# A change to a kernel

A Trainium2 kernel in raw Bass for eight cores. Each change is traced through the code before it is run; then its result is given, and at the end why.

## The inputs

From the reference program:

~~~python
kernel_name = 'mk_recurrent_d1_jaxref_1024_d7847b'
def setup_inputs(seed: int = 0):
    np.random.seed(seed)
    _w = jnp.asarray
    def _L0_attn_setup():
        import jax, jax.numpy as jnp
        import numpy as np
        D_MODEL, D_STATE, EXPAND = (1024, 64, 2)
        D_INNER = EXPAND * D_MODEL
        BATCH, SEQ = (4, 2048)
        def _scan_recurrence(a, b):
            def combine(e1, e2):
                a1, b1 = e1
                a2, b2 = e2
                return (a1 * a2, a2 * b1 + b2)
            _, h = jax.lax.associative_scan(combine, (a, b), axis=1)
            return h
        key = jax.random.key(seed)
        ks = jax.random.split(key, 7)
        s = lambda *d: 1.0 / np.sqrt(d[0])
        x = jax.random.normal(ks[0], (BATCH, SEQ, D_MODEL), dtype=jnp.float32)
        W_in = jax.random.normal(ks[1], (D_MODEL, 2 * D_INNER), dtype=jnp.float32) * s(D_MODEL)
        W_xp = jax.random.normal(ks[2], (D_INNER, 2 * D_STATE + 1), dtype=jnp.float32) * s(D_INNER)
        W_B = jax.random.normal(ks[3], (D_STATE, D_INNER), dtype=jnp.float32) * s(D_STATE)
        W_C = jax.random.normal(ks[4], (D_STATE, D_INNER), dtype=jnp.float32) * s(D_STATE)
        W_out = jax.random.normal(ks[5], (D_INNER, D_MODEL), dtype=jnp.float32) * s(D_INNER)
        D = jnp.ones((D_INNER,), dtype=jnp.float32)
        A_log = jnp.asarray(np.log(0.01), dtype=jnp.float32)
        return {'x': x, 'W_in': W_in, 'W_xp': W_xp, 'W_B': W_B, 'W_C': W_C, 'W_out': W_out, 'D': D, 'A_log': A_log}
    _L0_attn_in = _L0_attn_setup()
    def _L0_ffn_setup():
        import jax, jax.numpy as jnp
        import numpy as np
        TOP_K = 2
        key = jax.random.key(seed)
        ks = jax.random.split(key, 7)
        B_, S, D, F, E, R = (2, 2048, 1024, 4096, 4, 4)
        x = jax.random.normal(ks[0], (B_, S, D), dtype=jnp.float32)
        Wg = jax.random.normal(ks[1], (E, D), dtype=jnp.float32) * (1.0 / np.sqrt(D))
        bg = jnp.zeros((E,), dtype=jnp.float32)
        Wi = jax.random.normal(ks[2], (F, D), dtype=jnp.float32) * (1.0 / np.sqrt(D))
        Wo = jax.random.normal(ks[3], (D, F), dtype=jnp.float32) * (1.0 / np.sqrt(F))
        A = jax.random.normal(ks[4], (E, R, D), dtype=jnp.float32) * (1.0 / np.sqrt(D))
        Bm = jax.random.normal(ks[5], (E, F, R), dtype=jnp.float32) * 0.01
        return {'x': x, 'Wg': Wg, 'bg': bg, 'Wi': Wi, 'Wo': Wo, 'A': A, 'B': Bm}
    _L0_ffn_in = _L0_ffn_setup()
    _d = {
        "L0_attn_x": _L0_attn_in["x"],
        "L0_attn_W_in": _L0_attn_in["W_in"],
        "L0_attn_W_xp": _L0_attn_in["W_xp"],
        "L0_attn_W_B": _L0_attn_in["W_B"],
        "L0_attn_W_C": _L0_attn_in["W_C"],
        "L0_attn_W_out": _L0_attn_in["W_out"],
        "L0_attn_D": _L0_attn_in["D"],
        "L0_attn_A_log": _L0_attn_in["A_log"],
        "L0_ffn_Wg": _L0_ffn_in["Wg"],
        "L0_ffn_bg": _L0_ffn_in["bg"],
        "L0_ffn_Wi": _L0_ffn_in["Wi"],
        "L0_ffn_Wo": _L0_ffn_in["Wo"],
        "L0_ffn_A": _L0_ffn_in["A"],
        "L0_ffn_B": _L0_ffn_in["B"],
    }
    _x0 = _d["L0_attn_x"]
    _d["L0_attn_x"] = jax.random.normal(jax.random.fold_in(jax.random.key(seed), 1), (8, 4096, 1024), dtype=_x0.dtype)
    del _x0
    return _d
~~~

## The kernel

This version passes the check below. Parts that the changes do not touch are left out, as marked.

~~~python
import contextlib
import numpy as np
import ml_dtypes
import concourse.bass as bass
import concourse.mybir as mybir
from concourse.bass_utils import run_bass_kernel_spmd
F32 = mybir.dt.float32
BF16 = mybir.dt.bfloat16
AF = mybir.ActivationFunctionType
ALU = mybir.AluOpType
AX = mybir.AxisListType
S = 4096
DM = 1024
DI = 2048
DS = 64
FF = 4096
NE = 4
KC = DM // 128
MC = DI // 128
T = 512
NT = S // T
NB = T // 128
NG = 8
SET_EXP_LN = 6
SET_SILU = 18
AT_L2 = 4
AT_TR = (12, 20)
AT_LOW = 25
AT_GATE = 29
AT_SPREAD = 10
AT_FOLD = 12
AT_BC0 = 12
def build_program():
    nc = bass.Bass("TRN2", target_bir_lowering=False, dynamic_dma_scratch_size=8192)
    bfnp = ml_dtypes.bfloat16
    def din(name, shape):
        return nc.dram_tensor(name, shape, F32, kind="ExternalInput").ap()
    x_d = din("x", [S, DM])
    wi_d = din("wi", [NG * 2, 128, KC * 256])
    wo_d = din("wo", [16, 128, 4 * 512])
    win_d = din("w_in", [MC, 128, 2 * KC * 128])
    wout_d = din("w_out", [4, 128, 4 * DM])
    wbc_d = din("w_bc", [128, DI])
    wint_d = din("w_int", [KC, 128, MC * 128])
    wxp_d = din("w_xp", [128, MC * 129])
    apad_d = din("a_pad", [128, KC * 128])
    bstk_d = din("b_stk", [128, NG * 128])
    bg_d = din("bg", [128, NE])
    dcol_d = din("dcol", [128, MC])
    alog_d = din("a_log", [128, 1])
    out_d = nc.dram_tensor("out", [S, DM], F32, kind="ExternalOutput").ap()
    xnT_d = nc.dram_tensor("xnT", [NT, 128, KC * T], BF16, kind="Internal").ap()
    g_d = nc.dram_tensor("g", [S, DM], BF16, kind="Internal").ap()
    idb_d = nc.inline_tensor(np.eye(128, dtype=bfnp), name="c_idb").ap()
    sel = np.zeros((128, NE), np.float32)
    sel[16:16 + NE] = np.eye(NE)
    sel_d = nc.inline_tensor(sel, name="c_sel").ap()
    rank_d = nc.inline_tensor(np.tile(np.arange(NE, 0, -1, dtype=np.float32), (128, NB)), name="c_rank").ap()
    def load_act_set(e, setid):
        e.add_instruction(mybir.InstLoadActFuncSet(
            name=nc.get_next_instruction_name(), act_func_set_id=setid, ins=[], outs=[]))
    es = contextlib.ExitStack()
    with es:
        def sem(name):
            return es.enter_context(nc.semaphore(name))
        idb = es.enter_context(nc.sbuf_tensor("idb", [128, 128], BF16))
        selt = es.enter_context(nc.sbuf_tensor("selt", [128, NE], F32))
        rank = es.enter_context(nc.sbuf_tensor("rank", [128, NB * NE], F32))
        bgr = es.enter_context(nc.sbuf_tensor("bgr", [128, NE], F32))
        dcol = es.enter_context(nc.sbuf_tensor("dcol_s", [128, MC], F32))
        alog = es.enter_context(nc.sbuf_tensor("alog", [128, 1], F32))
        nacol = es.enter_context(nc.sbuf_tensor("nacol", [128, 1], F32))
        epsc = es.enter_context(nc.sbuf_tensor("epsc", [128, 1], F32))
        hcar = es.enter_context(nc.sbuf_tensor("hcar", [128, MC], F32))
        stat = [es.enter_context(nc.sbuf_tensor(f"stat{i}", [128, 12], F32)) for i in range(2)]
        mv = es.enter_context(nc.sbuf_tensor("mv", [128, 2 * NB], F32))
        lnv = es.enter_context(nc.sbuf_tensor("lnv", [128, NB], F32))
        rstd = es.enter_context(nc.sbuf_tensor("rstd", [128, NB], F32))
        def small(name, n):
            return es.enter_context(nc.sbuf_tensor(name, [128, n], F32))
# ... lines 81 to 84 left out
        arena = es.enter_context(nc.sbuf_tensor("arena", [128, 219168], mybir.dt.uint8))
        base = nc.sbuf_base - 219168
        top = [base]
        def region(n):
            at = top[0]
            top[0] += n
            return at
        def at(name, n, dt, addr):
            return nc.alloc_sbuf_tensor_at(name, [128, n], dt, offset=addr)
        r_wi, r_wo0, r_wo1, r_h = region(65536), region(32768), region(32768), region(32768)
        r_xnt, r_x, r_xn, r_mx = region(8192), region(8192), region(4128), region(4096)
        r_r1, r_v2, r_g = region(4096), region(4096), region(4096)
        r_ba, r_low, r_l, r_w, r_ex = region(4096), region(2048), region(2048), region(2048), region(8192)
        assert top[0] - base <= 219168, top[0] - base
        Wi = at("Wi", 32768, BF16, r_wi)
        Wo = at("Wo", 32768, BF16, r_wo0)
        h = at("h", FF // 128 * T, BF16, r_h)
        xnT = at("xnT_s", KC * T, BF16, r_xnt)
        xb = [at(f"xb{i}", DM, F32, r_x + 4096 * i) for i in range(2)]
        xh = [at(f"xh{i}", DM, F32, r_h + 4096 * i) for i in range(NB)]
        xnb = [at(f"xnb{i}", DM, BF16, r_xn + 2048 * i) for i in range(2)]
        m1x, mdx, w1x, w2x = (at(n, NB * 128, BF16, r_mx + 1024 * i)
                              for i, n in enumerate(("m1x", "mdx", "w1x", "w2x")))
        r1 = [at(f"r1_{i}", 1024, BF16, r_r1 + 2048 * i) for i in range(2)]
        v2 = [at(f"v2_{i}", 1024, BF16, r_v2 + 2048 * i) for i in range(2)]
        gout = at("gout", NB * 512, BF16, r_g)
        Bstk = at("Bstk", NG * 128, BF16, r_ba)
        Apad = at("Apad", KC * 128, BF16, r_ba + 2048)
        lowsb = at("lowsb", T, F32, r_low)
        L1 = at("L1", T, BF16, r_l)
        LD = at("LD", T, BF16, r_l + 1024)
# ... lines 116 to 120 left out
        WproD = at("WproD", KC * 128, BF16, r_mx + 2048)
        W_in = at("W_in", 32768, BF16, r_wi)
        W_out = at("W_out", 16384, BF16, r_wo0)
        ybf = [at(f"ybf{i}", MC * T, BF16, r_wo1 + 16384 * i) for i in range(2)]
# ... lines 125 to 128 left out
        szs = [at(f"szs{i}", T, BF16, r_h + 28672 + 1024 * i) for i in range(4)]
        xo = [at(f"xo{i}", DM, F32, a) for i, a in enumerate((r_x, r_x + 4096, r_mx, r_xnt))]
        bx = [at(f"bx{i}", T, F32, r_r1 + 2048 * i) for i in range(2)]
        hb = [at(f"hb{i}", T, F32, r_v2 + 2048 * i) for i in range(2)]
        t1 = [at(f"t1_{i}", T, F32, r_g + 2048 * i) for i in range(2)]
        WBC = at("WBC", DI, BF16, r_ba)
        arep = [at("arep0", T, F32, r_low), at("arep1", T, F32, r_l)]
        bcr = [at(f"bcr{i}", T, BF16, r_w + 1024 * i) for i in range(2)]
        rl = at("rl", T, F32, r_ex)
        la = at("la", T, F32, r_ex + 2048)
        gi = [at(f"gi{i}", DM, BF16, a) for i, a in enumerate((r_ex + 4096, r_ex + 6144, r_xnt + 4096, r_xnt + 6144))]
        tmp = [at("tmp0", T, F32, r_xn), at("tmp1", T, F32, r_xn + 2048)]
        PS = es.enter_context(nc.psum_tensor("ps", [128, 4096], F32))
        def bank(i):
            return PS[:, 512 * i:512 * (i + 1)]
# ... lines 144 to 150 left out
        s_x = [sem("s_x0"), sem("s_x1")]
        s_eps = sem("s_eps")
        s_zero = sem("s_zero")
        s_st = sem("s_st")
        s_mv = sem("s_mv")
        s_ln = sem("s_ln")
        s_rs = sem("s_rs")
        s_xn = sem("s_xn")
        s_tr = sem("s_tr")
        s_xt = sem("s_xt")
        s_xst = sem("s_xst")
        s_low = sem("s_low")
        s_lsb = sem("s_lsb")
        s_gt = sem("s_gt")
        s_gc = sem("s_gc")
        s_dif = sem("s_dif")
        s_m2 = sem("s_m2")
        s_ex = sem("s_ex")
        s_mx = sem("s_mx")
# ... lines 170 to 172 left out
        s_tile = sem("s_tile")
        s_upq = sem("s_upq")
        s_r1 = sem("s_r1")
        s_v1 = sem("s_v1")
# ... lines 177 to 208 left out
        s_gi = [sem(f"s_gi{i}") for i in range(4)]
        s_os = [sem(f"s_os{i}") for i in range(4)]
        def place(m):
            return m % 2 if m < NB * NT - 2 else m - (NB * NT - 2) + 2
        with nc.Block() as blk:
            @blk.sync
            def _(sp):
                def load_x(n):
                    sp.dma_start(out=xb[n % 2][:], in_=x_d[n * 128:(n + 1) * 128, :]).then_inc(s_x[n % 2], 16)
                for n in range(NB):
                    sp.dma_start(out=xh[n][:], in_=x_d[n * 128:(n + 1) * 128, :]).then_inc(s_xh[n], 16)
                sp.dma_start(out=idb[:], in_=idb_d).then_inc(s_id, 16)
                for dst, src in ((selt, sel_d), (rank, rank_d), (bgr, bg_d), (dcol, dcol_d), (alog, alog_d)):
                    sp.dma_start(out=dst[:], in_=src).then_inc(s_cst, 16)
                for t in range(NT):
                    sp.wait_ge(s_xt, NB * (t + 1))
                    sp.dma_start(out=xnT_d[t], in_=xnT[:]).then_inc(s_xst, 16)
                    if t + 1 < NT:
                        for b in range(NB):
                            n = NB * (t + 1) + b
                            if n - 2 >= NB:
                                sp.wait_ge(s_xn, n - 1)
                            load_x(n)
                    if t == NT - 1:
                        sp.wait_ge(s_xst, 16 * NT)
                        sp.wait_ge(s_upq, NG * NT)
                        sp.dma_start(out=xnTB[0][:], in_=xnT_d[0]).then_inc(s_xl[0], 16)
                    for half in range(2):
                        sp.wait_ge(s_g, 8 * t + 4 * half + 4)
                        sp.dma_start(out=g_d[t * T:(t + 1) * T, half * 512:(half + 1) * 512]
                                     .rearrange("(b p) d -> p b d", p=128),
                                     in_=gout.rearrange("p (b d) -> p b d", d=512)).then_inc(s_gst, 16)
                def load_xg(m):
                    i = place(m)
                    sp.dma_start(out=xo[i][:], in_=x_d[m * 128:(m + 1) * 128, :]).then_inc(s_xo[i], 16)
                    sp.dma_start(out=gi[i][:], in_=g_d[m * 128:(m + 1) * 128, :]).then_inc(s_gi[i], 16)
                def store(m):
                    i = place(m)
                    sp.wait_ge(s_ox, 2 * m + 2)
                    sp.dma_start(out=out_d[m * 128:(m + 1) * 128, :], in_=xo[i][:]).then_inc(s_os[i], 16)
                sp.wait_ge(s_gst, 16 * 2 * NT)
                sp.wait_ge(s_dn, 8 * NT)
                sp.dma_start(out=xnTB[1][:], in_=xnT_d[1]).then_inc(s_xl[1], 16)
                sp.wait_ge(s_fold, KC)
                load_xg(0)
                load_xg(1)
                for t in range(1, NT):
                    if t + 1 < NT:
                        sp.wait_ge(s_xz, 2 * MC * t)
                        sp.dma_start(out=xnTB[(t + 1) % 2][:], in_=xnT_d[t + 1]).then_inc(s_xl[(t + 1) % 2], 16)
                    for b in range(NB):
                        m = NB * (t - 1) + b
                        store(m)
                        sp.wait_ge(s_os[m % 2], 16 * (m // 2 + 1))
                        load_xg(m + 2)
                    if t == NT - 1:
                        sp.wait_ge(s_xz, 2 * MC * t)
                        sp.wait_ge(s_dlm, NT)
                        load_xg(NB * NT - 2)
                        load_xg(NB * NT - 1)
                for m in range(NB * (NT - 1), NB * NT):
                    store(m)
                sp.wait_ge(s_os[0], 16 * (NB * NT // 2 - 1))
                sp.wait_ge(s_os[1], 16 * (NB * NT // 2 - 1))
                sp.wait_ge(s_os[2], 16)
                sp.wait_ge(s_os[3], 16)
            @blk.gpsimd
            def _(pool):
                def load_wi(i):
                    pool.dma_start(out=Wi[:, i * 2048:(i + 1) * 2048], in_=wi_d[i]).then_inc(s_wi[i], 16)
                for n in range(NB - 1):
                    pool.wait_ge(s_xh[n], 16)
                pool.dma_start(out=Apad[:], in_=apad_d).then_inc(s_ap, 16)
                load_wi(0)
                load_wi(1)
                pool.dma_start(out=Bstk[:], in_=bstk_d).then_inc(s_bst, 16)
                for i in range(2, 16):
                    load_wi(i)
                for i in range(16):
                    pool.dma_start(out=Wo[:, i * 2048:(i + 1) * 2048], in_=wo_d[i]).then_inc(s_wo[i], 16)
                def load_wint(kc):
                    pool.dma_start(out=winT[kc % 2][:], in_=wint_d[kc]).then_inc(s_wit[kc % 2], 16)
                pool.wait_ge(s_tr, NB * NT)
                pool.dma_start(out=Wxp[:], in_=wxp_d).then_inc(s_wxp, 16)
                pool.wait_ge(s_xn, NB * NT)
                load_wint(0)
                load_wint(1)
                for mc in range(MC):
                    if mc % 2 == 0:
                        pool.wait_ge(s_upq, NG * (NT - 1) + mc // 2 + 1)
                    if mc == MC - 2:
                        pool.wait_ge(s_xl[0], 16)
                    pool.dma_start(out=W_in[:, mc * 2048:(mc + 1) * 2048], in_=win_d[mc]).then_inc(s_wi[mc], 16)
                pool.wait_ge(s_tile, 9 * NT)
                pool.dma_start(out=WBC[:], in_=wbc_d).then_inc(s_wbc, 16)
                for kc in range(2, KC):
                    pool.wait_ge(s_fold, kc - 1)
                    load_wint(kc)
                pool.wait_ge(s_dn, 8 * (NT - 1) + 4)
                for i in range(4):
                    pool.dma_start(out=W_out[:, i * 4096:(i + 1) * 4096], in_=wout_d[i]).then_inc(s_wo[i], 16)
                def softplus(t):
                    pool.wait_ge(s_dl, 4 * t + 4)
                    pool.tensor_tensor(rl[:], rl[:], la[:], op=ALU.add).then_inc(s_spl, 1)
                softplus(0)
                for t in range(NT):
                    for mc in range(MC):
                        n = MC * t + mc
                        if t + 1 < NT:
                            pool.wait_ge(s_hs, n + 1)
                            pool.tensor_copy(hcar[:, mc:mc + 1], hb[n % 2][:, T - 1:T]).then_inc(s_hc, 1)
                        if mc == 9 and t + 1 < NT:
                            softplus(t + 1)
            @blk.tensor
            def _(pe):
                def transposes(n, bk):
                    pe.wait_ge(s_xn, n + 1)
                    pb = bank(bk).bitcast(BF16)
                    for kc in range(KC):
                        mm = pe.transpose(pb[:, kc * 128:(kc + 1) * 128], xnb[n % 2][:, kc * 128:(kc + 1) * 128],
                                          idb[:])
                    mm.then_inc(s_tr, 1)
                def low(t, bk):
                    pe.wait_ge(s_xt, NB * (t + 1))
                    for kc in range(KC):
                        mm = pe.matmul(bank(bk), Apad[:, kc * 128:(kc + 1) * 128], xnT[:, kc * T:(kc + 1) * T],
                                       start=(kc == 0), stop=(kc == KC - 1))
                    mm.then_inc(s_low, 1)
                def gates(t, bk):
                    pe.wait_ge(s_lsb, t + 1)
                    for b in range(NB):
                        mm = pe.matmul(bank(bk)[:, b * NE:(b + 1) * NE], lowsb[:, b * 128:(b + 1) * 128], selt[:],
                                       start=True, stop=True)
                    mm.then_inc(s_gt, 1)
                def spread(t, bks):
                    pe.wait_ge(s_mx, 10 * (t + 1))
                    for src, bk in zip((m1x, mdx, w1x, w2x), bks):
                        for b in range(NB):
                            mm = pe.matmul(bank(bk)[:, b * 128:(b + 1) * 128], src[:, b * 128:(b + 1) * 128], idb[:],
                                           start=True, stop=True)
                        mm.then_inc(s_sp, 1)
                def rank_pass(g, src, opens):
                    for q in range(4):
                        mm = pe.matmul(bank(4 * (g % 2) + q), Bstk[32 * q:32 * q + 32, g * 128:(g + 1) * 128],
                                       src[32 * q:32 * q + 32, :], start=(q in opens), stop=(q not in opens),
                                       tile_position=(32 * q, 0), skip_group_check=True)
                    return mm
                def base(t, g, q, opens):
                    if t == 0 and q % 2 == 0:
                        pe.wait_ge(s_wi[2 * g + q // 2], 16)
                    for kc in range(KC):
                        c = (2 * g + q // 2) * 2048 + kc * 256 + (q % 2) * 128
                        mm = pe.matmul(bank(4 * (g % 2) + q), Wi[:, c:c + 128], xnT[:, kc * T:(kc + 1) * T],
                                       start=(opens and kc == 0), stop=(kc == KC - 1), skip_group_check=True)
                    return mm
                def section(t, g):
                    if g > 0:
                        pe.wait_ge(s_r1, 16 * t + 2 * g)
                        mm = rank_pass(g - 1, LD, ())
                    if g < NG:
                        mm = rank_pass(g, L1, () if t == 0 and g == 0 else (2, 3))
                    mm.then_inc(s_tile, 1)
                def up(t):
                    for g in range(NG):
# ... lines 373 to 386 left out
                        if t == 0 and g == 0:
                            base(t, g, 2, True)
                            base(t, g, 3, True).then_inc(s_upq, 1)
                            spread(0, (4, 5, 6, 7))
                            pe.wait_ge(s_l, 2)
                            pe.wait_ge(s_bst, 16)
                            section(t, g)
                        else:
                            section(t, g)
                            base(t, g, 2, False)
                            base(t, g, 3, False).then_inc(s_upq, 1)
                def fold(kc):
                    if kc == 0:
                        pe.wait_ge(s_wxp, 16)
                    pe.wait_ge(s_wit[kc % 2], 16 * (kc // 2 + 1))
                    if kc >= 4:
                        pe.wait_ge(s_fcp, 2 * (kc - 3))
                    for i in range(MC):
                        mm = pe.matmul(bank(4 + kc % 4)[:, 0:129], winT[kc % 2][:, i * 128:(i + 1) * 128],
                                       Wxp[:, i * 129:(i + 1) * 129], start=(i == 0), stop=(i == MC - 1))
                    mm.then_inc(s_fold, 1)
                def raw_bc(t):
                    pe.wait_ge(s_xl[t % 2], 16 * (t // 2 + 1))
                    for kc in range(KC):
                        mm = pe.matmul(bank(0), WproBC[:, kc * 128:(kc + 1) * 128], xnTB[t % 2][:, kc * T:(kc + 1) * T],
                                       start=(kc == 0), stop=(kc == KC - 1))
                    mm.then_inc(s_bcm, 1)
                    for kc in range(KC):
                        mm = pe.matmul(bank(1), WproD[:, kc * 128:(kc + 1) * 128], xnTB[t % 2][:, kc * T:(kc + 1) * T],
                                       start=(kc == 0), stop=(kc == KC - 1))
                    mm.then_inc(s_dlm, 1)
                def down(t):
                    last = t == NT - 1
                    for half in range(2):
                        if half == 0:
                            pe.wait_ge(s_v2, 16 * t + 14)
                        else:
                            if last:
                                pe.wait_ge(s_fcp, 2 * KC)
                            else:
                                pe.wait_ge(s_lsb, t + 2)
                                pe.wait_ge(s_gc, 15 * (t + 1) + 1)
                        for fc in range(32):
                            if half == 0:
                                if fc == AT_L2:
                                    section(t, NG)
                                if not last:
                                    if fc == AT_TR[0]:
                                        pe.wait_ge(s_v2, 16 * t + 16)
                                        transposes(NB * (t + 1), 4)
                                        transposes(NB * (t + 1) + 1, 5)
                                    if fc == AT_TR[1]:
                                        transposes(NB * (t + 1) + 2, 6)
                                        transposes(NB * (t + 1) + 3, 7)
                                    if fc == AT_LOW:
                                        low(t + 1, 4)
                                    if fc == AT_GATE:
                                        gates(t + 1, 5)
                                elif fc >= AT_FOLD and fc % 2 == 0 and (fc - AT_FOLD) // 2 < KC:
                                    if fc == AT_FOLD:
                                        pe.wait_ge(s_v2, 16 * t + 16)
                                    fold((fc - AT_FOLD) // 2)
                                if fc % 2 == 0:
                                    pe.wait_ge(s_h, 16 * t + fc // 2 + 1)
                            else:
                                if fc == AT_SPREAD and not last:
                                    pe.wait_ge(s_g, 8 * t + 4)
                                    spread(t + 1, (0, 1, 2, 3))
                                if fc == AT_BC0 and last:
                                    pe.wait_ge(s_g, 8 * t + 4)
                                    raw_bc(0)
                            if t == 0 and fc % 4 == 0:
                                pe.wait_ge(s_wo[8 * half + fc // 4], 16)
                            for b in range(NB):
                                mm = pe.matmul(bank(4 * half + b), h[:, fc * T + b * 128:fc * T + (b + 1) * 128],
                                               Wo[:, (32 * half + fc) * 512:(32 * half + fc + 1) * 512],
                                               start=(fc == 0), stop=(fc == 31), skip_group_check=True)
                                if fc == 31:
                                    mm.then_inc(s_dn, 1)
                pe.wait_ge(s_id, 16)
# ... lines 467 to 506 left out
                def out_pass(t, u, mc, bk):
                    b, half = u // 2, u % 2
                    return pe.matmul(bank(bk), ybf[t % 2][:, mc * T + b * 128:mc * T + (b + 1) * 128],
                                     W_out[:, mc * DM + half * 512:mc * DM + (half + 1) * 512],
                                     start=(mc == 0), stop=(mc == MC - 1))
                def out_unit(t, u, bk):
                    for mc in range(MC):
                        if u == 0:
                            pe.wait_ge(s_y, MC * t + mc + 1)
                        if t == 0 and u == 0 and mc % 4 == 0:
                            pe.wait_ge(s_wo[mc // 4], 32)
                        mm = out_pass(t, u, mc, bk)
                    mm.then_inc(s_ou, 1)
# ... lines 520 to 547 left out
            def _(dve):
                def stats(n):
                    if n < NB:
                        dve.wait_ge(s_xh[n], 16)
                    else:
                        dve.wait_ge(s_x[n % 2], 16 * ((n - NB) // 2 + 1))
                    src = xh[n] if n < NB else xb[n % 2]
                    for i in range(2):
                        dve.bn_stats(stat[n % 2][:, 6 * i:6 * i + 6], src[:, 512 * i:512 * i + 512]
                                     ).then_inc(s_st, 1)
                    dve.wait_ge(s_st, 2 * n + 2)
                    b = n % NB
                    dve.bn_aggr(mv[:, 2 * b:2 * b + 2], stat[n % 2][:]).then_inc(s_mv, 1)
                def norm(n):
                    dve.wait_ge(s_rs, n + 1)
                    if n >= 2:
                        dve.wait_ge(s_tr, n - 1)
                    src = xh[n] if n < NB else xb[n % 2]
                    dve.tensor_scalar(xnb[n % 2][:], src[:], mv[:, 2 * (n % NB):2 * (n % NB) + 1],
                                      rstd[:, n % NB:n % NB + 1],
                                      op0=ALU.subtract, op1=ALU.mult).then_inc(s_xn, 1)
                gc = [0]
                def chain(inst):
                    gc[0] += 1
                    inst.then_inc(s_gc, 1)
                    dve.wait_ge(s_gc, gc[0])
                def v(t):
                    return t.rearrange("p (b e) -> p b e", e=NE)
                def wide(t):
                    return t[:].unsqueeze(2).broadcast_to([128, NB, NE])
                def gate(t, bk):
                    dve.wait_ge(s_gt, t + 1)
                    if t == 0:
                        dve.wait_ge(s_cst, 16 * 5)
                    chain(dve.tensor_tensor(v(lg), v(bank(bk)[:, 0:NB * NE]),
                                            bgr[:].unsqueeze(1).broadcast_to([128, NB, NE]), op=ALU.add))
                    chain(dve.reduce_max(m1[:].unsqueeze(2), v(lg), axis=AX.X))
                    dve.tensor_tensor(v(dif), v(lg), wide(m1), op=ALU.subtract).then_inc(s_dif, 1)
                    dve.wait_ge(s_dif, t + 1)
                    chain(dve.tensor_scalar(raw[:], dif[:], 0.0, None, op0=ALU.is_ge))
                    chain(dve.tensor_tensor(key[:], raw[:], rank[:], op=ALU.mult))
                    chain(dve.reduce_max(k1[:].unsqueeze(2), v(key), axis=AX.X))
                    chain(dve.tensor_tensor(v(msk1), v(key), wide(k1), op=ALU.is_ge))
                    chain(dve.scalar_tensor_tensor(dif2[:], msk1[:], -1e30, dif[:], op0=ALU.mult, op1=ALU.add))
                    dve.reduce_max(m2[:].unsqueeze(2), v(dif2), axis=AX.X).then_inc(s_m2, 1)
                    dve.wait_ge(s_m2, t + 1)
                    chain(dve.tensor_tensor(v(raw), v(dif2), wide(m2), op=ALU.is_ge))
                    chain(dve.tensor_tensor(key[:], raw[:], rank[:], op=ALU.mult))
                    chain(dve.reduce_max(k2[:].unsqueeze(2), v(key), axis=AX.X))
                    chain(dve.tensor_tensor(v(msk2), v(key), wide(k2), op=ALU.is_ge))
                    chain(dve.tensor_tensor(msk2[:], msk2[:], msk1[:], op=ALU.subtract))
                    dve.wait_ge(s_ex, 2 * t + 2)
                    chain(dve.reduce_sum(ssum[:].unsqueeze(2), v(exv), axis=AX.X))
                    chain(dve.reciprocal(w1c[:], ssum[:]))
                    chain(dve.tensor_tensor(w2c[:], e2[:], w1c[:], op=ALU.mult))
                    for src, dst in ((msk1, m1x), (msk2, mdx)):
                        for q in range(4):
                            dve.tensor_copy(
                                dst.rearrange("p (b c) -> p b c", c=128)[:, :, 32 * q:32 * q + 16]
                                .rearrange("p b (e r) -> p b e r", r=4),
                                v(src).unsqueeze(3).broadcast_to([128, NB, NE, 4])).then_inc(s_mx, 1)
                    for src, dst in ((w1c, w1x), (w2c, w2x)):
                        dve.tensor_copy(dst.rearrange("p (b c) -> p b c", c=128),
                                        src[:].unsqueeze(2).broadcast_to([128, NB, 128])).then_inc(s_mx, 1)
                def masked(t, bks):
                    if t > 0:
                        dve.wait_ge(s_tile, 9 * t)
                    dve.wait_ge(s_lsb, t + 1)
                    for i, dst in enumerate((L1, LD)):
                        dve.wait_ge(s_sp, 4 * t + i + 1)
                        dve.tensor_tensor(dst[:], bank(bks[i]), lowsb[:], op=ALU.mult).then_inc(s_l, 1)
                def first(t, g, pr):
                    n = 16 * t + 2 * g + pr
                    dve.wait_ge(s_r1, n + 1)
                    if g == 0 and pr == 0:
                        dve.wait_ge(s_wr, 2 * (t + 1))
                        if t > 0:
                            dve.wait_ge(s_dn, 8 * t)
                    dve.tensor_tensor(h[:, (4 * g + 2 * pr) * T:(4 * g + 2 * pr + 2) * T].rearrange("p (c t) -> p c t", t=T),
                                      r1[pr].rearrange("p (c t) -> p c t", t=T),
                                      w1r[:].unsqueeze(1).broadcast_to([128, 2, T]), op=ALU.mult).then_inc(s_v1, 1)
                def second(t, g):
                    for pr in range(2):
                        n = 16 * t + 2 * g + pr
                        dve.wait_ge(s_tile, 9 * t + g + 2)
                        if n >= 2:
                            dve.wait_ge(s_h, n - 1)
                        b0 = 4 * (g % 2) + 2 * pr
                        dve.scalar_tensor_tensor(v2[pr].rearrange("p (c t) -> p c t", t=T),
                                                 PS[:, 512 * b0:512 * b0 + 1024].rearrange("p (c t) -> p c t", t=T), 0.0,
                                                 w2r[:].unsqueeze(1).broadcast_to([128, 2, T]),
                                                 op0=ALU.max, op1=ALU.mult).then_inc(s_v2, 1)
                    for pr in range(2):
                        n = 16 * t + 2 * g + pr
                        hp = h[:, (4 * g + 2 * pr) * T:(4 * g + 2 * pr + 2) * T]
                        dve.wait_ge(s_v2, n + 1)
                        dve.wait_ge(s_v1, n + 1)
                        dve.tensor_tensor(hp, hp, v2[pr][:], op=ALU.add).then_inc(s_h, 1)
# ... lines 646 to 659 left out
                for t in range(NT):
                    nxt = NB * (t + 1)
                    more = t + 1 < NT
                    for g in range(NG):
                        if g > 0:
                            second(t, g - 1)
                        first(t, g, 0)
                        if more and g in (1, 2, 5, 6):
                            stats(nxt + (1, 2, 5, 6).index(g))
                        if more and g in (3, 4):
                            norm(nxt + g - 3)
                        first(t, g, 1)
                    second(t, NG - 1)
                    if more:
                        norm(nxt + 2)
                        norm(nxt + 3)
                        gate(t + 1, 5)
                        masked(t + 1, (0, 1))
                for kc in range(KC):
                    dve.wait_ge(s_fold, kc + 1)
                    pf = bank(4 + kc % 4)
                    dve.tensor_copy(WproBC[:, kc * 128:(kc + 1) * 128], pf[:, 1:129]).then_inc(s_fcp, 1)
                    dve.tensor_copy(WproD[:, kc * 128:(kc + 1) * 128], pf[:, 0:1].broadcast_to([128, 128])
                                    ).then_inc(s_fcp, 1)
                N = MC * NT
                def unit(t, u, bk):
# ... lines 686 to 690 left out
                    if u % 2 == 0:
                        dve.wait_ge(s_gi[i], 16 * (m // 2 + 1 if i < 2 else 1))
                        dve.wait_ge(s_xo[i], 16 * (m // 2 + 1 if i < 2 else 1))
                    if k >= 2:
                        dve.wait_ge(s_ox, k - 1)
# ... lines 696 to 699 left out
                for n in range(N + 2):
                    t, mc = divmod(n, MC)
                    if n <= N and n % 2 == 0 and n // 2 >= 9:
                        k = n // 2 - 9
                        unit(k // 8, k % 8, 7)
                    if n < N:
                        dve.wait_ge(s_bce, 4 * (n // 2) + (1 if n % 2 == 0 else 3))
                        dve.wait_ge(s_xze, 2 * n + 1)
                        dve.tensor_tensor(bx[n % 2][:], Bsb[n % 4][:], xis[n % 4][:], op=ALU.mult).then_inc(s_bx, 1)
# ... lines 709 to 717 left out
                    if 1 <= n <= N:
                        k = n - 1
                        dve.wait_ge(s_hs, k + 1)
                        dve.wait_ge(s_bce, 4 * (k // 2) + (2 if k % 2 == 0 else 4))
                        if k >= 2:
                            dve.wait_ge(s_y, k - 1)
                        elif k == 0:
                            dve.wait_ge(s_gst, 16 * 2 * NT)
                        dve.tensor_tensor(t1[k % 2][:], Csb[k % 4][:], hb[k % 2][:], op=ALU.mult).then_inc(s_ch, 1)
                    if n < N:
# ... lines 728 to 734 left out
                        dve.tensor_tensor_scan(hb[n % 2][:], arep[t % 2][:], bx[n % 2][:],
                                               0.0 if t == 0 else hcar[:, mc:mc + 1], op0=ALU.mult, op1=ALU.add
                                               ).then_inc(s_hs, 1)
                    if 1 <= n <= N:
# ... lines 739 to 744 left out
            @blk.scalar
            def _(act):
                def inv_std(n):
                    act.wait_ge(s_mv, n + 1)
                    b = n % NB
                    act.activation(lnv[:, b:b + 1], mv[:, 2 * b + 1:2 * b + 2], AF.Ln, bias=epsc[:]).then_inc(s_ln, 1)
                    act.wait_ge(s_ln, n + 1)
                    act.activation(rstd[:, b:b + 1], lnv[:, b:b + 1], AF.Exp, scale=-0.5).then_inc(s_rs, 1)
                def evict_xnT(n, bk):
                    t, b = divmod(n, NB)
                    act.wait_ge(s_tr, n + 1)
                    if t > 0:
                        act.wait_ge(s_xst, 16 * t)
                    act.activation(xnT.rearrange("p (k t) -> p k t", t=T)[:, :, b * 128:(b + 1) * 128],
                                   bank(bk).bitcast(BF16).rearrange("p (k t) -> p k t", t=128), AF.Identity
                                   ).then_inc(s_xt, 1)
                def evict_low(t, bk):
                    act.wait_ge(s_low, t + 1)
                    if t > 0:
                        act.wait_ge(s_l, 2 * t)
                    act.activation(lowsb[:], bank(bk), AF.Identity).then_inc(s_lsb, 1)
                def exps(t):
                    act.wait_ge(s_dif, t + 1)
                    act.activation(exv[:], dif[:], AF.Exp).then_inc(s_ex, 1)
                    act.wait_ge(s_m2, t + 1)
                    act.activation(e2[:], m2[:], AF.Exp).then_inc(s_ex, 1)
                def weights(t, bks):
                    if t > 0:
                        act.wait_ge(s_v2, 16 * t)
                    for i, dst in enumerate((w1r, w2r)):
                        act.wait_ge(s_sp, 4 * t + 3 + i)
                        act.activation(dst[:], bank(bks[i]), AF.Identity).then_inc(s_wr, 1)
                def first(t, g, pr):
                    n = 16 * t + 2 * g + pr
                    act.wait_ge(s_tile, 9 * t + g + 1)
                    if pr == 1:
                        act.wait_ge(s_upq, NG * t + g + 1)
                    if n >= 2:
                        act.wait_ge(s_v1, n - 1)
                    b0 = 4 * (g % 2) + 2 * pr
                    act.activation(r1[pr][:], PS[:, 512 * b0:512 * b0 + 1024], AF.Relu).then_inc(s_r1, 1)
                def gunits(t, half):
                    k = 2 * t + half
                    if k > 0:
                        act.wait_ge(s_gst, 16 * k)
                    for b in range(NB):
                        act.wait_ge(s_dn, 8 * t + 4 * half + b + 1)
                        act.activation(gout[:, b * 512:(b + 1) * 512], bank(4 * half + b), AF.Silu).then_inc(s_g, 1)
# ... lines 793 to 812 left out
                for b in range(NB - 1):
                    inv_std(b)
                evict_xnT(0, 4)
                inv_std(NB - 1)
                for b in range(1, NB):
                    evict_xnT(b, 4 + b)
                evict_low(0, 4)
                exps(0)
# ... lines 821 to 825 left out
                for t in range(NT):
                    nxt = NB * (t + 1)
                    more = t + 1 < NT
                    for g in range(NG):
                        first(t, g, 0)
                        if more and g in (2, 3, 6, 7):
                            inv_std(nxt + (2, 3, 6, 7).index(g))
                        first(t, g, 1)
                    if more:
                        for b in range(NB):
                            evict_xnT(nxt + b, 4 + b)
                        evict_low(t + 1, 4)
                        exps(t + 1)
                    load_act_set(act, SET_SILU)
                    gunits(t, 0)
                    if more:
                        weights(t + 1, (2, 3))
                    else:
                        act.wait_ge(s_nac, 2)
                        delta(0)
# ... lines 846 to 868 left out
_NC_CACHE = {}
def kernel(L0_attn_x, L0_attn_W_in, L0_attn_W_xp, L0_attn_W_B, L0_attn_W_C,
           L0_attn_W_out, L0_attn_D, L0_attn_A_log, L0_ffn_Wg, L0_ffn_bg,
           L0_ffn_Wi, L0_ffn_Wo, L0_ffn_A, L0_ffn_B):
    f32 = np.float32
    def c(a):
        return np.ascontiguousarray(a, f32)
    x = c(np.asarray(L0_attn_x, f32))
    W_in = np.asarray(L0_attn_W_in, f32)
    W_xp = np.asarray(L0_attn_W_xp, f32)
    W_out = np.asarray(L0_attn_W_out, f32)
    Wg = np.asarray(L0_ffn_Wg, f32)
    Am = np.asarray(L0_ffn_A, f32)
    Bm = np.asarray(L0_ffn_B, f32)
    wi = c(np.asarray(L0_ffn_Wi, f32).T.reshape(KC, 128, 16, 256).transpose(2, 1, 0, 3)).reshape(16, 128, -1)
    wo = c(np.asarray(L0_ffn_Wo, f32).T.reshape(8, 4, 128, 2, 512).transpose(3, 0, 2, 1, 4)).reshape(16, 128, -1)
    win = c(W_in.reshape(KC, 128, 2, MC, 128).transpose(3, 1, 2, 0, 4)).reshape(MC, 128, -1)
    wout = c(W_out.reshape(4, 4, 128, DM).transpose(0, 2, 1, 3)).reshape(4, 128, -1)
    wbc = c(np.concatenate([np.asarray(L0_attn_W_B, f32), np.asarray(L0_attn_W_C, f32)], 0))
    wint = c(W_in[:, :DI].reshape(KC, 128, MC, 128).transpose(0, 3, 2, 1)).reshape(KC, 128, -1)
    wxp = c(W_xp.reshape(MC, 128, 129).transpose(1, 0, 2)).reshape(128, -1)
    a_cols = np.zeros((DM, 128), f32)
    b_rows = np.zeros((128, NG, 128), f32)
    for q in range(4):
        for e in range(NE):
            for r in range(4):
                a_cols[:, 32 * q + 4 * e + r] = Am[e, r]
                b_rows[32 * q + 4 * e + r] = Bm[e, :, r].reshape(NG, 4, 128)[:, q]
    a_cols[:, 16:16 + NE] = Wg.T
    a_pad = c(a_cols.reshape(KC, 128, 128).transpose(1, 0, 2)).reshape(128, -1)
    bg = c(np.tile(np.asarray(L0_ffn_bg, f32).reshape(1, NE), (128, 1)))
    dcol = c(np.asarray(L0_attn_D, f32).reshape(MC, 128).T)
    a_log = c(np.tile(np.asarray(L0_attn_A_log, f32).reshape(1, 1), (128, 1)))
    key = "v2"
    if key not in _NC_CACHE:
        _NC_CACHE[key] = build_program()
    nc = _NC_CACHE[key]
    shared = dict(wi=wi, wo=wo, w_in=win, w_out=wout, w_bc=wbc, w_int=wint, w_xp=wxp, a_pad=a_pad,
                  b_stk=c(b_rows.reshape(128, -1)), bg=bg, dcol=dcol, a_log=a_log)
    in_maps = [dict(x=c(x[i]), **shared) for i in range(8)]
    res = run_bass_kernel_spmd(nc, in_maps, core_ids=list(range(8)))
    return np.stack([res.results[i]["out"] for i in range(8)], axis=0)
~~~

## The check

Each version is built for the chip and then run in the instruction-level simulator with its race detector on. The run must end, and the outputs must be finite and agree with the reference within bounds. A version can fail by a data race, a semaphore race, a deadlock, NaN or inf, wrong values, a read of memory that it has not written, or a refusal by the build. The simulator fills memory that was never written with NaN and refuses most reads of bytes that still belong to an earlier tile.

## Change 1, to the kernel above

~~~diff
--- before.py
+++ after.py
@@ -24,7 +24,6 @@
 SET_EXP_LN = 6
 SET_SILU = 18
 AT_L2 = 4
-AT_TR = (12, 20)
 AT_LOW = 25
 AT_GATE = 29
 AT_SPREAD = 10
@@ -102,6 +101,7 @@
         xnT = at("xnT_s", KC * T, BF16, r_xnt)
         xb = [at(f"xb{i}", DM, F32, r_x + 4096 * i) for i in range(2)]
         xh = [at(f"xh{i}", DM, F32, r_h + 4096 * i) for i in range(NB)]
+        xq = [at(f"xq{i}", DM, BF16, r_ex + 4096 + 2048 * i) for i in range(2)]
         xnb = [at(f"xnb{i}", DM, BF16, r_xn + 2048 * i) for i in range(2)]
         m1x, mdx, w1x, w2x = (at(n, NB * 128, BF16, r_mx + 1024 * i)
                               for i, n in enumerate(("m1x", "mdx", "w1x", "w2x")))
@@ -157,6 +157,7 @@
         s_rs = sem("s_rs")
         s_xn = sem("s_xn")
         s_tr = sem("s_tr")
+        s_xq = [sem("s_xq0"), sem("s_xq1")]
         s_xt = sem("s_xt")
         s_xst = sem("s_xst")
         s_low = sem("s_low")
@@ -215,20 +216,33 @@
             def _(sp):
                 def load_x(n):
                     sp.dma_start(out=xb[n % 2][:], in_=x_d[n * 128:(n + 1) * 128, :]).then_inc(s_x[n % 2], 16)
+                def quarters(n):
+                    sp.wait_ge(s_xn, n + 1)
+                    if n - 2 >= NB:
+                        sp.wait_ge(s_tr, n - 1)
+                    for j in range(4):
+                        sp.dma_start(out=xq[n % 2][32 * j:32 * j + 32, :].rearrange("r (a c) -> r a c", c=256),
+                                     in_=xnb[n % 2][:, 256 * j:256 * j + 256].rearrange("(a r) c -> r a c", r=32)
+                                     ).then_inc(s_xq[n % 2], 16)
                 for n in range(NB):
                     sp.dma_start(out=xh[n][:], in_=x_d[n * 128:(n + 1) * 128, :]).then_inc(s_xh[n], 16)
                 sp.dma_start(out=idb[:], in_=idb_d).then_inc(s_id, 16)
                 for dst, src in ((selt, sel_d), (rank, rank_d), (bgr, bg_d), (dcol, dcol_d), (alog, alog_d)):
                     sp.dma_start(out=dst[:], in_=src).then_inc(s_cst, 16)
                 for t in range(NT):
-                    sp.wait_ge(s_xt, NB * (t + 1))
+                    if t == 0:
+                        sp.wait_ge(s_xt, NB)
+                    else:
+                        sp.wait_ge(s_tr, NB * (t + 1))
                     sp.dma_start(out=xnT_d[t], in_=xnT[:]).then_inc(s_xst, 16)
                     if t + 1 < NT:
                         for b in range(NB):
                             n = NB * (t + 1) + b
                             if n - 2 >= NB:
-                                sp.wait_ge(s_xn, n - 1)
+                                quarters(n - 2)
                             load_x(n)
+                        quarters(NB * (t + 2) - 2)
+                        quarters(NB * (t + 2) - 1)
                     if t == NT - 1:
                         sp.wait_ge(s_xst, 16 * NT)
                         sp.wait_ge(s_upq, NG * NT)
@@ -288,7 +302,8 @@
                     pool.dma_start(out=Wo[:, i * 2048:(i + 1) * 2048], in_=wo_d[i]).then_inc(s_wo[i], 16)
                 def load_wint(kc):
                     pool.dma_start(out=winT[kc % 2][:], in_=wint_d[kc]).then_inc(s_wit[kc % 2], 16)
-                pool.wait_ge(s_tr, NB * NT)
+                pool.wait_ge(s_xq[0], 64 * (NB * (NT - 1) // 2))
+                pool.wait_ge(s_xq[1], 64 * (NB * (NT - 1) // 2))
                 pool.dma_start(out=Wxp[:], in_=wxp_d).then_inc(s_wxp, 16)
                 pool.wait_ge(s_xn, NB * NT)
                 load_wint(0)
@@ -324,12 +339,15 @@
                 def transposes(n, bk):
                     pe.wait_ge(s_xn, n + 1)
                     pb = bank(bk).bitcast(BF16)
+                    xv = xnb[n % 2].rearrange("p (j k c) -> p j k c", j=4, c=32)
                     for kc in range(KC):
-                        mm = pe.transpose(pb[:, kc * 128:(kc + 1) * 128], xnb[n % 2][:, kc * 128:(kc + 1) * 128],
-                                          idb[:])
+                        mm = pe.transpose(pb[:, kc * 128:(kc + 1) * 128], xv[:, :, kc, :], idb[:])
                     mm.then_inc(s_tr, 1)
                 def low(t, bk):
-                    pe.wait_ge(s_xt, NB * (t + 1))
+                    if t == 0:
+                        pe.wait_ge(s_xt, NB)
+                    else:
+                        pe.wait_ge(s_tr, NB * (t + 1))
                     for kc in range(KC):
                         mm = pe.matmul(bank(bk), Apad[:, kc * 128:(kc + 1) * 128], xnT[:, kc * T:(kc + 1) * T],
                                        start=(kc == 0), stop=(kc == KC - 1))
@@ -431,14 +449,8 @@
                                 if fc == AT_L2:
                                     section(t, NG)
                                 if not last:
-                                    if fc == AT_TR[0]:
+                                    if fc == AT_LOW:
                                         pe.wait_ge(s_v2, 16 * t + 16)
-                                        transposes(NB * (t + 1), 4)
-                                        transposes(NB * (t + 1) + 1, 5)
-                                    if fc == AT_TR[1]:
-                                        transposes(NB * (t + 1) + 2, 6)
-                                        transposes(NB * (t + 1) + 3, 7)
-                                    if fc == AT_LOW:
                                         low(t + 1, 4)
                                     if fc == AT_GATE:
                                         gates(t + 1, 5)
@@ -560,12 +572,23 @@
                     dve.bn_aggr(mv[:, 2 * b:2 * b + 2], stat[n % 2][:]).then_inc(s_mv, 1)
                 def norm(n):
                     dve.wait_ge(s_rs, n + 1)
-                    if n >= 2:
+                    if NB <= n - 2:
+                        dve.wait_ge(s_xq[n % 2], 64 * ((n - 2 - NB) // 2 + 1))
+                    elif n >= 2:
                         dve.wait_ge(s_tr, n - 1)
                     src = xh[n] if n < NB else xb[n % 2]
                     dve.tensor_scalar(xnb[n % 2][:], src[:], mv[:, 2 * (n % NB):2 * (n % NB) + 1],
                                       rstd[:, n % NB:n % NB + 1],
                                       op0=ALU.subtract, op1=ALU.mult).then_inc(s_xn, 1)
+                def turn(n):
+                    t, b = divmod(n, NB)
+                    dve.wait_ge(s_xq[n % 2], 64 * ((n - NB) // 2 + 1))
+                    if b == 0:
+                        dve.wait_ge(s_xst, 16 * t)
+                        dve.wait_ge(s_upq, NG * t)
+                    dve.transpose(xnT.rearrange("p (k t) -> p k t", t=T)[:, :, b * 128:(b + 1) * 128]
+                                  .rearrange("p k (a r) -> p a k r", r=32),
+                                  xq[n % 2].rearrange("p (a k c) -> p a k c", a=4, c=32)).then_inc(s_tr, 1)
                 gc = [0]
                 def chain(inst):
                     gc[0] += 1
@@ -672,7 +695,11 @@
                     second(t, NG - 1)
                     if more:
                         norm(nxt + 2)
+                        turn(nxt)
                         norm(nxt + 3)
+                        turn(nxt + 1)
+                        turn(nxt + 2)
+                        turn(nxt + 3)
                         gate(t + 1, 5)
                         masked(t + 1, (0, 1))
                 for kc in range(KC):
@@ -751,10 +778,8 @@
                     act.wait_ge(s_ln, n + 1)
                     act.activation(rstd[:, b:b + 1], lnv[:, b:b + 1], AF.Exp, scale=-0.5).then_inc(s_rs, 1)
                 def evict_xnT(n, bk):
-                    t, b = divmod(n, NB)
+                    b = n % NB
                     act.wait_ge(s_tr, n + 1)
-                    if t > 0:
-                        act.wait_ge(s_xst, 16 * t)
                     act.activation(xnT.rearrange("p (k t) -> p k t", t=T)[:, :, b * 128:(b + 1) * 128],
                                    bank(bk).bitcast(BF16).rearrange("p (k t) -> p k t", t=128), AF.Identity
                                    ).then_inc(s_xt, 1)
@@ -832,8 +857,6 @@
                             inv_std(nxt + (2, 3, 6, 7).index(g))
                         first(t, g, 1)
                     if more:
-                        for b in range(NB):
-                            evict_xnT(nxt + b, 4 + b)
                         evict_low(t + 1, 4)
                         exps(t + 1)
                     load_act_set(act, SET_SILU)
@@ -880,7 +903,9 @@
     Wg = np.asarray(L0_ffn_Wg, f32)
     Am = np.asarray(L0_ffn_A, f32)
     Bm = np.asarray(L0_ffn_B, f32)
-    wi = c(np.asarray(L0_ffn_Wi, f32).T.reshape(KC, 128, 16, 256).transpose(2, 1, 0, 3)).reshape(16, 128, -1)
+    W_in = W_in.reshape(4, KC, 32, 2 * DI).transpose(1, 0, 2, 3).reshape(DM, 2 * DI)
+    Wi_T = np.asarray(L0_ffn_Wi, f32).T.reshape(4, KC, 32, FF).transpose(1, 0, 2, 3).reshape(DM, FF)
+    wi = c(Wi_T.reshape(KC, 128, 16, 256).transpose(2, 1, 0, 3)).reshape(16, 128, -1)
     wo = c(np.asarray(L0_ffn_Wo, f32).T.reshape(8, 4, 128, 2, 512).transpose(3, 0, 2, 1, 4)).reshape(16, 128, -1)
     win = c(W_in.reshape(KC, 128, 2, MC, 128).transpose(3, 1, 2, 0, 4)).reshape(MC, 128, -1)
     wout = c(W_out.reshape(4, 4, 128, DM).transpose(0, 2, 1, 3)).reshape(4, 128, -1)
@@ -895,6 +920,7 @@
                 a_cols[:, 32 * q + 4 * e + r] = Am[e, r]
                 b_rows[32 * q + 4 * e + r] = Bm[e, :, r].reshape(NG, 4, 128)[:, q]
     a_cols[:, 16:16 + NE] = Wg.T
+    a_cols = a_cols.reshape(4, KC, 32, 128).transpose(1, 0, 2, 3).reshape(DM, 128)
     a_pad = c(a_cols.reshape(KC, 128, 128).transpose(1, 0, 2)).reshape(128, -1)
     bg = c(np.tile(np.asarray(L0_ffn_bg, f32).reshape(1, NE), (128, 1)))
     dcol = c(np.asarray(L0_attn_D, f32).reshape(MC, 128).T)
~~~

### Trace

1. The diff, in order:
- `AT_TR` goes.
- `xq[0]`, `xq[1]`: [128, 1024] BF16 at `r_ex + 4096` and `r_ex + 6144`.
- `s_xq[0]`, `s_xq[1]`: two new semaphores.
- SP: `quarters(n)`, four DMAs from `xnb[n % 2]` into `xq[n % 2]`. The `xnT` store waits on `s_tr` for t > 0. `quarters(n - 2)` replaces `wait_ge(s_xn, n - 1)`, and two further calls follow the b loop.
- Pool: the wait before `Wxp` moves from `s_tr` to `s_xq`.
- PE: `transposes` reads permuted columns, `low` waits on `s_tr` for t > 0, and transposes for later tiles leave `down`.
- DVE: `norm` waits on `s_xq`, and `turn(n)` with a 32x32 transpose is added, four calls per tile.
- ACT: `evict_xnT` leaves the tile loop.
- Host: rows of `W_in`, `Wi_T` and `a_cols` are permuted.

2. Space. `r_ex` is 8192 bytes; `xq` fills bytes 4096 to 8191. The printed sharers are `gi[0]` and `gi[1]`, loaded only after `sp.wait_ge(s_fold, KC)`, long after the last `turn`. `rl` and `la` occupy the lower 4096. Lines 116 to 120 are left out, so other names there are not judged. The arena does not grow.

3. Is the feature permutation consistent? For t = 0, `xv[:, :, kc, :]` takes columns 256j + 32kc + c to partition 32j + c. For later tiles the DMA puts `xnb[32a + r, 256j + 32k + c]` at `xq[32j + r, 256a + 32k + c]`. `turn` transposes block (a, k), giving `xnT[32j + c, k, 32a + r]`. The two layouts agree. On the host, reshape (4, KC, 32) transposed to (KC, 4, 32) puts row 256j + 32k + c at 128k + 32j + c. `win` and `wint` are both built after `W_in` is permuted, so they follow.

4. Operands. The DVE transpose has BF16 SBUF input and output with equal shapes [128, 4, 8, 32], whole 32x32 blocks. The DMA source `.rearrange("(a r) c -> r a c", r=32)` steps 32 partitions in a later dim. The Trainium skill's page "DMA: Bandwidth & Descriptors" states that such an SBUF-side pattern builds and runs but mis-addresses on the chip, since the partition comes from dim 0 only. Whether the simulator follows the flat reading or that one is not known. It remains a second hazard, and the tracing goes on with the flat reading.

5. The `xnT` overwrite. The removed ACT evictions carried `wait_ge(s_xst, 16 * t)`. `turn` at b == 0 carries the same wait and adds `wait_ge(s_upq, NG * t)`. For n = 4 this means s_xst >= 16 and s_upq >= 8, so the store of tile 0 and all its base matmuls are finished. `low(1)` waits s_tr >= 8: four PE increments plus four turns. `norm(5)` waits s_tr >= 4 before any turn, so the two incrementing engines are ordered.

6. First tile of `quarters`, SP at t = 0:
- n = 4: `n - 2` is 2, only load. n = 5: same.
- n = 6: `quarters(4)`, then `load_x(6)`. n = 7: `quarters(5)`, then `load_x(7)`.
- After the loop: `quarters(6)` and `quarters(7)`, since NB * 2 - 2 = 6.
Counts afterwards: `s_xq[0]` = 128 and `s_xq[1]` = 128. `norm(6)` waits 64, `turn(4)` waits 64, `turn(6)` waits 128. `quarters(6)` waits s_tr >= 5, which is `turn(4)`. Does this cycle? DVE runs norm(6), turn(4), norm(7), turn(5), turn(6), while SP needs turn(4), then norm(7) and turn(5). Each wait is met, so it does not.

7. Second tile, SP at t = 1. It waits s_tr >= 8 and stores `xnT`. Then b = 0 gives n = 8, `n - 2` = 6, and `if n - 2 >= NB` holds. Thus `quarters(n - 2)` is `quarters(6)` again, although it was issued at the end of t = 0. Likewise n = 9 issues `quarters(7)` a second time. Is the repeat guarded? The function's waits, s_xn >= 7 and s_tr >= 5, are already met. Four more DMAs read `xnb[0]`, rewrite `xq[0]` and take `s_xq[0]` from 128 to 192. Their write of `xq[0]` is ordered after `turn(6)` by s_tr >= 8, so that side is clean.

8. The next writer of `xnb[0]` is `norm(8)`. Its wait is `64 * ((8 - 2 - 4) // 2 + 1)` = 128, reached by the first `quarters(6)`. The repeat's completion would show only at 192, and `norm(8)` does not wait for that. Is there another path? `norm(8)` follows s_rs, then stats(8), then `load_x(8)` on `s_x[0]`. That load is issued after the repeated DMAs by SP. The same DMA page states that completion is not FIFO per issuing engine, so the load's completion does not cover the earlier reads. Its own semaphore differs from `s_xq[0]`. Nothing orders the repeat's read of `xnb[0]` before `norm(8)` writes it. The same holds for `norm(9)`, which waits 128 on `s_xq[1]`, against the repeated `quarters(7)` on `xnb[1]`.

9. Downstream. `quarters(8)` is issued at n = 10. `turn(8)` waits `64 * ((8 - 4) // 2 + 1)` = 192. That value is reachable by 64 + 64 + 64 from quarters 4, 6 and 6 again, without `quarters(8)`. The count of 192 alone therefore does not keep `turn(8)` from reading `xq[0]` while `quarters(8)` writes it. That write comes after `norm(8)`, because `quarters(8)` itself waits s_xn >= 9.

10. Middle and last trips. Each t from 1 to 6 repeats two calls, so the surplus grows by 64 per parity per tile. At t = 6, n = 28 repeats `quarters(26)`. The nominal total is 14 * 64 = 896 per parity; the issued total is 20 * 64 = 1280. The Pool wait of 896 before `Wxp` is thus met early, and if `Wxp` shares `xnb`'s bytes (its declaration is left out) it would land on live data. Waits pass early rather than late, so no hang follows from the surplus.

11. Removed PE and ACT work. `low(t + 1, 4)` keeps `wait_ge(s_v2, 16 * t + 16)`, so banks 4 and 5 are free of DVE readers. `evict_low` waits s_low. No bank fault arises there.

12. Weighing. The earliest fault on the flat reading is the unordered pair at tile 1: the repeated `quarters(6)` DMAs reading `xnb[0]` against `norm(8)` writing it. It is unordered on every schedule. The 192 wait and the partition-stepping DMA source rank behind it. The forecast is a reported data race.

Verdict before the run: it fails with a data race (chance of passing: 4 in 100).

### Result

The version was refused by the build.

~~~text
AssertionError: Cannot rearrange SBTensorHandle or PSumTensorHandle across different partitions
  line 930, in kernel: _NC_CACHE[key] = build_program()
  line 215, in build_program: @blk.sync
  line 242, in _: quarters(n - 2)
  line 225, in quarters: in_=xnb[n % 2][:, 256 * j:256 * j + 256].rearrange("(a r) c -> r a c", r=32)
~~~

## Trying a fix

The build refuses the source of the DMA in `quarters`: `.rearrange("(a r) c -> r a c", r=32)` splits the partition dimension of `xnb[n % 2][:, 256 * j:256 * j + 256]` and moves one part behind dim 0. Step 4 saw this pattern, but expected it to build. The change set it off with line 225, reached from line 242. A repair can move each block from partitions 32a.. to partitions 32j.. with the partition as dim 0 on both sides. That takes one DMA per pair (a, j), sixteen calls adding 256 per row tile, so each 64 in the waits on `s_xq` becomes 256. The fault of steps 7 to 9 stands behind it: for b = 0 and 1 at t >= 1, `quarters(n - 2)` repeats the calls made after the previous b loop. Those two trips must only load; the earlier calls' waits already order `load_x(n)` behind `norm(n - 2)`.

~~~diff
--- before.py
+++ after.py
@@ -222,7 +222,8 @@
                         sp.wait_ge(s_tr, n - 1)
                     for j in range(4):
-                        sp.dma_start(out=xq[n % 2][32 * j:32 * j + 32, :].rearrange("r (a c) -> r a c", c=256),
-                                     in_=xnb[n % 2][:, 256 * j:256 * j + 256].rearrange("(a r) c -> r a c", r=32)
-                                     ).then_inc(s_xq[n % 2], 16)
+                        for a in range(4):
+                            sp.dma_start(out=xq[n % 2][32 * j:32 * j + 32, 256 * a:256 * a + 256],
+                                         in_=xnb[n % 2][32 * a:32 * a + 32, 256 * j:256 * j + 256]
+                                         ).then_inc(s_xq[n % 2], 16)
                 for n in range(NB):
                     sp.dma_start(out=xh[n][:], in_=x_d[n * 128:(n + 1) * 128, :]).then_inc(s_xh[n], 16)
@@ -239,5 +240,5 @@
                         for b in range(NB):
                             n = NB * (t + 1) + b
-                            if n - 2 >= NB:
+                            if b >= 2:
                                 quarters(n - 2)
                             load_x(n)
@@ -303,6 +304,6 @@
                 def load_wint(kc):
                     pool.dma_start(out=winT[kc % 2][:], in_=wint_d[kc]).then_inc(s_wit[kc % 2], 16)
-                pool.wait_ge(s_xq[0], 64 * (NB * (NT - 1) // 2))
-                pool.wait_ge(s_xq[1], 64 * (NB * (NT - 1) // 2))
+                pool.wait_ge(s_xq[0], 256 * (NB * (NT - 1) // 2))
+                pool.wait_ge(s_xq[1], 256 * (NB * (NT - 1) // 2))
                 pool.dma_start(out=Wxp[:], in_=wxp_d).then_inc(s_wxp, 16)
                 pool.wait_ge(s_xn, NB * NT)
@@ -574,5 +575,5 @@
                     dve.wait_ge(s_rs, n + 1)
                     if NB <= n - 2:
-                        dve.wait_ge(s_xq[n % 2], 64 * ((n - 2 - NB) // 2 + 1))
+                        dve.wait_ge(s_xq[n % 2], 256 * ((n - 2 - NB) // 2 + 1))
                     elif n >= 2:
                         dve.wait_ge(s_tr, n - 1)
@@ -583,5 +584,5 @@
                 def turn(n):
                     t, b = divmod(n, NB)
-                    dve.wait_ge(s_xq[n % 2], 64 * ((n - NB) // 2 + 1))
+                    dve.wait_ge(s_xq[n % 2], 256 * ((n - NB) // 2 + 1))
                     if b == 0:
                         dve.wait_ge(s_xst, 16 * t)
~~~

Every `quarters` operand is now a plain [32, 256] slice, and each n from 4 to 31 is issued once. `norm(8)` and `turn(6)` wait for 512, which needs both `quarters(4)` and `quarters(6)`; the last count is 14 * 256 = 3584. The wait chain among SP and DVE closes without a cycle. The refusal stopped the build before the PE and DVE blocks, so the three-dimensional input of `pe.transpose` and the four-dimensional `dve.transpose` are untried. Those two are the main risk. Chance of passing: 60 in 100.

The patched version was refused by the build.

~~~text
AssertionError: matmul: the stationary operand (lhsT) lowers to [[1024, 128], [256, 4], [1, 32]], which must be a [K, M] pattern with exactly one free dimension (got 3 dims including the partition dim); slice or rearrange lhsT so its free dims merge (the compiler back end: "RHS AP can only have one free dimension")
  line 931, in kernel: _NC_CACHE[key] = build_program()
  line 338, in build_program: @blk.tensor
  line 481, in _: transposes(b, 4 + b)
  line 345, in transposes: mm = pe.transpose(pb[:, kc * 128:(kc + 1) * 128], xv[:, :, kc, :], idb[:])
~~~

### A second try, on top of the first

The first fault is gone: the SP block now builds, and another fault that it hid shows, this time in the PE block. `transposes` passes `xv[:, :, kc, :]`, which the change introduced. In it j steps 256 columns and c steps 1, so it lowers to [[1024, 128], [256, 4], [1, 32]]. The stationary operand may have one free dimension, and 4 runs of 32 at a step of 256 cannot merge into one. A repair can make each group of 128 permuted columns contiguous. `norm` can do that for n < NB by writing feature 256j + 32k + c to column 128k + 32j + c, after which `transposes` reads the plain slice. Only tile 0 uses `transposes`, likely with `norm` from left-out lines. Later tiles must keep the natural order, which `quarters` and `turn` permute themselves.

~~~diff
--- before.py
+++ after.py
@@ -341,7 +341,7 @@
                     pe.wait_ge(s_xn, n + 1)
                     pb = bank(bk).bitcast(BF16)
-                    xv = xnb[n % 2].rearrange("p (j k c) -> p j k c", j=4, c=32)
                     for kc in range(KC):
-                        mm = pe.transpose(pb[:, kc * 128:(kc + 1) * 128], xv[:, :, kc, :], idb[:])
+                        mm = pe.transpose(pb[:, kc * 128:(kc + 1) * 128], xnb[n % 2][:, kc * 128:(kc + 1) * 128],
+                                          idb[:])
                     mm.then_inc(s_tr, 1)
                 def low(t, bk):
@@ -579,5 +579,9 @@
                         dve.wait_ge(s_tr, n - 1)
                     src = xh[n] if n < NB else xb[n % 2]
-                    dve.tensor_scalar(xnb[n % 2][:], src[:], mv[:, 2 * (n % NB):2 * (n % NB) + 1],
+                    dst, val = xnb[n % 2][:], src[:]
+                    if n < NB:
+                        dst = xnb[n % 2].rearrange("p (k j c) -> p j k c", j=4, c=32)
+                        val = src.rearrange("p (j k c) -> p j k c", j=4, c=32)
+                    dve.tensor_scalar(dst, val, mv[:, 2 * (n % NB):2 * (n % NB) + 1],
                                       rstd[:, n % NB:n % NB + 1],
                                       op0=ALU.subtract, op1=ALU.mult).then_inc(s_xn, 1)
~~~

Each stationary operand is again one run of 128 columns, and for tile 0 partition 32j + c of chunk k still receives feature 256j + 32k + c, so the host permutation holds. No wait or count moves. New risk: `tensor_scalar` takes three free dimensions on both sides. Still untried is `dve.transpose` with its stepped output, which the build may refuse or the simulator may block differently. The waits on `s_xq` and `s_tr` appear closed, so that instruction weighs most. Chance of passing: 62 in 100.

The patched version passed the check.

The run confirms that the sixteen DMAs per row tile, the plain stationary slice, the permuted `norm` for tile 0 and `dve.transpose` build and give agreeing outputs; the patched version was not run on a chip. The patch cures both refusals and keeps the change, at the price of more DMAs. The hunk `if b >= 2:` was never run without the others, so the repeated calls are not proven to fail, although the first try calls them a fault. That the left-out lines call `norm` for tile 0 was inferred.

## Why change 1 failed

The first rule comes from the message: an SBUF handle may not be rearranged across partitions. The Trainium skill's DMA page says that such a view on SBUF builds and runs but mis-addresses; this builder refuses it. The second rule comes from the second run: outside `perf_mode=DoubleRow`, a matmul's or transpose's stationary operand has exactly one free dimension after its free dims merge.

Before the change neither rule was at stake. No DMA regrouped the rows of `xnb`, and `transposes` read 128 adjacent columns per chunk. The change broke each rule in its own place, and the refusal in the SP block hid the one in the PE block.

On a chip. The build refuses this version, so no program exists and nothing reaches a chip.

The trace in hindsight. Step 4 went wrong. It saw that the DMA source "steps 32 partitions in a later dim", then wrote that "the tracing goes on with the flat reading". It took the page's "builds and runs" as proof that this builder would accept the view, and step 12 ranked the view last. A refusal at build comes before any race.

Step 4 also checked the operands of the DVE transpose and the DMA, but not the one of `pe.transpose`. Step 3 checked which columns `xv[:, :, kc, :]` selects, and rightly found the layouts equal, but no step asked whether the PE may take them as one operand.

The counts of steps 7 and 9 hold: `quarters(6)` and `quarters(7)` are called again at n = 8 and n = 9, and the surplus lets the count of 192 in `turn(8)` be reached without `quarters(8)`. Step 8, and with it "It is unordered on every schedule" in step 12, goes too far. `norm(8)` follows the full count of `load_x(8)`, which SP issues after the repeated DMAs. Within one ring a later packet's write comes after an earlier packet's read, and a load of 128 rows posts its increments from all sixteen engines. So on each ring the load's increment comes after the repeat's reads of `xnb[0]`, and that the completion is not FIFO in general does not show a race here. No run tested the repeated calls. The patched version does not make them, since `if b >= 2:` guards the call. Step 10's totals, 896 and 1280, also hold.

To carry over. When a change adds a DMA that regroups rows of an SBUF tile, check whether its `rearrange` splits or reorders dim 0. When it gives the PE a strided stationary operand, check that the free dims merge into one. Settle both as build questions before any ordering question.
